# A change to a kernel

A Trainium2 kernel in Tile for eight cores. Each change is traced through the code before it is run; then its result is given, and at the end why.

## The inputs

From the reference program:

~~~python
kernel_name = 'mk_decoder_postln_d1_seqx_r2_634e94'
~~~

The reference program's inputs, by name, type and shape, before any split over the cores:

~~~text
x: bfloat16 [2, 2048, 512]
ctx_1024: bfloat16 [2, 77, 512]
L0_attn_qkv_w: bfloat16 [512, 1536]
L0_attn_qkv_b: bfloat16 [1536]
L0_attn_proj_w: bfloat16 [512, 512]
L0_attn_proj_b: bfloat16 [512]
L0_xattn_Wq: bfloat16 [512, 512]
L0_xattn_Wk: bfloat16 [512, 512]
L0_xattn_Wv: bfloat16 [512, 512]
L0_xattn_Wo: bfloat16 [512, 512]
L0_xattn_bo: bfloat16 [512]
L0_xattn_gx: bfloat16 [512]
L0_xattn_bx: bfloat16 [512]
L0_xattn_gl: bfloat16 [512]
L0_xattn_bl: bfloat16 [512]
L0_ffn_router_w: bfloat16 [8, 512]
L0_ffn_w1: bfloat16 [8, 512, 2048]
L0_ffn_b1: bfloat16 [8, 2048]
L0_ffn_w2: bfloat16 [8, 2048, 512]
L0_ffn_b2: bfloat16 [8, 512]
~~~

## The kernel

This version passes the check below. Parts that the changes do not touch are left out, as marked.

~~~python
import numpy as np
import ml_dtypes
import concourse.bass as bass
import concourse.mybir as mybir
from concourse.kernels.custom_comms.mesh import tile_mesh_allgather_device, tile_mesh_alltoall_device
F32, BF, F16, I32 = mybir.dt.float32, mybir.dt.bfloat16, mybir.dt.float16, mybir.dt.int32
ACT = mybir.ActivationFunctionType
OP = mybir.AluOpType
AX = mybir.AxisListType
SYNC = mybir.DependencyInfo(mybir.DependencyClass.Sync, mybir.DependencyReason.DATA)
GROUPS = [list(range(8))]
ALL = ("core_a", "core_b", "hbm")
EPS = 1e-5
SHIFT = 45.0
W = 516
CAP = 768
NB = CAP // 128
CAPA = 384
NA = CAPA // 128
# ... lines 20 to 28 left out
def kernel(tc, ins, outs):
    nc = tc.nc
    V, S, G, T = nc.vector, nc.scalar, nc.gpsimd, nc.tensor
    out_flat = outs[0][:, :, :].rearrange("b n d -> (b n) d")
    pid = nc.partition_id()
    g = pid % 4
    bt = pid // 4
    bt_v = nc.vector.partition_id() // 4
    def const(arr, name):
# ... lines 38 to 51 stand in the diff
    cfa[:, :, 1:9] = np.arange(8) - 8
    cfa[:, :, 9] = (np.arange(128) // 32) % 2 == 0
    cfa[:, :, 10] = (np.arange(128) // 32) % 2
    cfa[:, :, 11:19] = np.arange(8)
    for core in range(8):
        for r in range(2):
            cfa[core, :, 19 + 32 * r : 35 + 32 * r] = np.arange(16) < r * 8 + core
            cfa[core, :, 35 + 32 * r : 51 + 32 * r] = np.arange(16) == r * 8 + core
    c_cf = const(cfa, "c_cf")
    from contextlib import ExitStack
    with ExitStack() as es:
        P1 = es.enter_context(tc.sbuf_pool(name="p1", bufs=1))
        P2 = es.enter_context(tc.sbuf_pool(name="p2", bufs=2))
        PP = es.enter_context(tc.psum_pool(name="pp", bufs=1))
        DR = es.enter_context(tc.tile_pool(name="dr", bufs=1, space=bass.MemoryType.DRAM))
        xpool = ExitStack()
        PX = xpool.enter_context(tc.sbuf_pool(name="px", bufs=1))
        def ps_m(shape, dt=F32):
            return PP.tile(shape, dt, tag="m", bufs=2, name="ps_m")
        xin = []
        xsh = ins["x"][:, :, :].rearrange("o (q t p) d -> q p (o t) d", q=4, p=128)
        for q in range(4):
            xin.append(PX.tile([128, 4, 512], BF, tag=f"xin{q}", bufs=1, name=f"xin{q}"))
# ... lines 75 to 87 left out
        eid, io8 = cf[:, 0:1], cf[:, 1:9]
# ... lines 89 to 94 left out
        ones = P1.tile([128, 128], BF, name="ones")
# ... lines 96 to 98 left out
        idh = P1.tile([128, 128], F16, name="idh")
# ... lines 100 to 102 left out
        b1 = P1.tile([128, 16], F32, name="b1")
# ... lines 104 to 106 left out
        def qk_bias():
            pt = ps_m([128, 2], BF)
            T.transpose(pt[:], vq[:], idb[0:2, 0:2])
            V.tensor_copy(bqk32[:], pt[:])
        def small_vectors():
            pt = ps_m([128, 68], BF)
# ... lines 113 to 131 left out
        def kmat(name, key):
            t = (PX if name in ("wk", "wv") else P1).tile([128, 4, 512], BF, name=name)
            nc.sync.dma_start(t[:], ins[key][:, :].rearrange("(k p) n -> p k n", p=128))
            return t
        wk, wv = kmat("wk", "L0_xattn_Wk"), kmat("wv", "L0_xattn_Wv")
        wq, wo = kmat("wq", "L0_xattn_Wq"), kmat("wo", "L0_xattn_Wo")
# ... lines 138 to 145 stand in the diff
            p = vv.shape[0]
            y = P2.tile([p, n], F32, name="nt_y" + tag)
            t = P2.tile([p, n], F32, name="nt_t" + tag)
            V.tensor_scalar(y[:].bitcast(I32), vv.bitcast(I32), -0.5, 1597463007.0, op0=OP.mult, op1=OP.add)
            for _ in range(3):
                V.tensor_tensor(t[:], y[:], y[:], op=OP.mult)
                V.scalar_tensor_tensor(t[:], t[:], -0.5, vv, op0=OP.mult, op1=OP.mult)
                V.scalar_tensor_tensor(y[:], t[:], 1.5, y[:], op0=OP.add, op1=OP.mult)
            return y
        def stats(src, p, tag):
            st = P2.tile([p, 6], F32, name="st" + tag)
            mv = P2.tile([p, 2], F32, name="mv" + tag)
# ... lines 158 to 160 left out
        mhalf = P1.tile([128, 2], F32, name="mhalf")
        V.memset(mhalf[:], -0.5)
        def rs_pair(mv, p, tag):
            vv = P2.tile([p, 2], F32, name="vv" + tag)
            rs = P2.tile([p, 2], F32, name="rs" + tag)
# ... lines 166 to 184 left out
        def x_transpose(i, t2):
            pt = ps_m([128, 4, 256], BF)
# ... lines 187 to 209 left out
        class Fill:
            def __init__(self):
                self.q, self.now, self.due, self.pe, self.scale = [], 0, None, True, 1
            def add(self, gen, delay=0, pe=True):
                self.q.append((self.now + delay, pe, gen))
            def step(self, pe=True):
                self.now += 1
                ran = False
                while self.q:
                    start, first_pe, gen = self.q[0]
                    if self.due is None:
                        due, need = start, first_pe
                    else:
                        due, need = self.due, self.pe
                    if self.now < due or (need and not pe):
                        break
# ... lines 226 to 231 stand in the diff
                        self.due = None
                return ran
            def drain(self):
                while self.q:
                    self.step()
        fill, fill2 = Fill(), Fill()
        scores, probs, acc = {}, {}, {}
        chk = P1.tile([128, 96], F32, name="chk")
        def warm(n):
            w = PP.tile([128, 512], F32, tag="s", bufs=2, name="warm")
            for _ in range(n):
                T.matmul(w[:], ones[:], wide[:], start=True, stop=True)
        negmax, sel4 = {}, []
        def row_max(r):
# ... lines 246 to 250 left out
            for qt in range(4):
                for hp in range(2):
                    for h in range(2):
                        r0 = h * 64
                        m2 = P2.tile([128, 2], F32, name="m2")
# ... lines 256 to 263 left out
            pt = ps_m([4, 512], BF)
# ... lines 265 to 278 left out
        def s_exp(r, kc, hp):
            pt = PX.tile([128, 2, 512], BF, name="pt", bufs=6)
# ... lines 281 to 294 left out
        def finish(r):
            o, sm = acc.pop(r)
            if r < 3:
                ob = PX.tile([128, 512], F32, name="ob")
                V.tensor_copy(ob[:], o[:])
            else:
                ob = o
            tr = PX.tile([128, 512], F32, name="tr")
            V.transpose(tr[:], sm[:])
            rq = chk[:, r * 16 : r * 16 + 16]
            V.reciprocal(rq, tr[:].rearrange("p (j i) -> p j i", i=32)[:, :, 0])
            rx = PX.tile([128, 512], F32, name="rx")
            V.tensor_copy(rx[:].rearrange("p (j i) -> p j i", i=32), rq.unsqueeze(2).broadcast_to([128, 16, 32]))
            rc = PX.tile([128, 512], F32, name="rc")
            V.transpose(rc[:], rx[:])
            snd = P2.tile([128, 2, 4, 128], BF, name="snd")
            V.tensor_tensor(snd[:, 0].rearrange("p a b -> p (a b)"), ob[:], rc[:], op=OP.mult)
            V.tensor_copy(snd[:, 1], snd[:, 0])
            return snd[:].rearrange("p b q t -> p (b q) t")
        def attention(on_round):
# ... lines 315 to 319 left out
            for i, (r, kc) in enumerate(seq):
                for hp in range(2):
                    s_exp(r, kc, hp)
                    if hp == 0 and i > 0:
                        av_mm(*seq[i - 1], quiet=not ran)
                        ran = False
                        if kc == 0:
                            on_round(r - 1, finish(r - 1))
                    ran |= fill.step(pe=hp == 0 or i > 13)
                    ran |= fill2.step()
# ... lines 330 to 336 stand in the diff
        xpb = P1.tile([128, 4, 512], F32, name="xpb")
        bob = P1.tile([128, 512], F32, name="bob")
        bqc = P1.tile([128, 4], F32, name="bqc")
        def setup():
            small_vectors()
            mv = stats(ctx[:], 77, "c")
            vv = P2.tile([77, 1], F32, name="vvc")
            V.tensor_scalar(vv[:], mv[:, 1:2], 1.0, EPS, op0=OP.mult, op1=OP.add)
            rsc = P2.tile([77, 1], F32, name="rsc")
            G.tensor_tensor(rsc[:], vv[:], mhalf[0:77, 0:1], op=OP.pow)
            blb = PX.tile([128, 4], BF, name="blb")
# ... lines 348 to 354 left out
            pt = ps_m([128, 4, 128], BF)
# ... lines 356 to 385 left out
            p = ps_m([128, 4])
# ... lines 387 to 391 left out
        evs = P1.tile([128, 4, 8], F32, name="evs")
        agx = DR.tile([4, 8, 128, W], F16, name="agx")
        agf = DR.tile([4, 8, 128, 512], BF, name="agf")
        evo = P1.tile([128, 2], F32, name="evo")
        fins = [P1.tile([128, 512], BF, name=f"fin{r}") for r in range(4)]
# ... lines 397 to 408 stand in the diff
            rs = rs_pair(mv, 128, "a")
            z = P2.tile([128, 512], BF, name="z", bufs=1)
            V.tensor_scalar(z[:], res[:], mv[:, 0:1], rs[:, 1:2], op0=OP.subtract, op1=OP.mult)
# ... lines 412 to 434 stand in the diff
                xmT = []
                for par in range(2):
                    sq = PP.tile([128, 4, 77], F32, tag="s", bufs=2, name="sq")
                    for m in range(4):
                        T.matmul(sq[:, m], QT[64 * par : 64 * par + 64, m], KT[64 * par : 64 * par + 64, m], start=True, stop=True)
                    mq = P2.tile([128, 4], F32, name="mq")
                    V.tensor_reduce(mq[:], sq[:], op=OP.max, axis=AX.X)
                    mn = P2.tile([128, 4], BF, name="mn")
                    V.tensor_scalar(mn[:], mq[:], -1.0, None, op0=OP.mult)
                    st = PP.tile([4, 128], BF, tag="s", bufs=2, name="sqt")
                    T.transpose(st[:], mn[:], idb[:])
                    t = PX.tile([4, 128], BF, name="xmT", bufs=2)
                    V.tensor_copy(t[:], st[:])
                    xmT.append(t)
            for m in range(4):
                for par in range(2):
# ... lines 451 to 460 stand in the diff
                for m in range(4):
                    T.matmul(pa[:, m], pe[:, par, m], Vc[:, 2 * m + par], start=True, stop=True)
# ... lines 463 to 480 stand in the diff
            rs = rs_pair(mv, 128, "b")
            xx = P2.tile([128, W], F16, name="xx")
# ... lines 483 to 495 stand in the diff
            nm = P2.tile([128, 1], F32, name="nm")
            V.tensor_reduce(nm[:], lg[:], op=OP.max, axis=AX.X)
            nn = P2.tile([128, 1], F32, name="nn")
            V.tensor_scalar(nn[:], nm[:], -1.0, None, op0=OP.mult)
            eq = P2.tile([128, 8], F32, name="eq")
            V.tensor_scalar(eq[:], lg[:], nm[:], None, op0=OP.is_ge)
            V.tensor_tensor(eq[:], eq[:], io8, op=OP.mult)
            ev = P2.tile([128, 1], F32, name="ev")
            V.tensor_reduce(ev[:], eq[:], op=OP.min, axis=AX.X)
            V.tensor_scalar(ev[:], ev[:], 8.0, None, op0=OP.add)
# ... lines 506 to 512 stand in the diff
            V.reciprocal(se[:], se[:])
            V.tensor_copy(xx[:, 512:513], se[:])
            V.memset(xx[:, 513:W], 0.0)
            tile_mesh_allgather_device(tc, agx[r], xx[:], "R p f -> S R p f", replica_groups=GROUPS, stream="x")
            if r == 3:
                gelu_ready = P2.tile([1, 1], F32, name="gelu_ready")
# ... lines 519 to 524 stand in the diff
        V.memset(doneF[:], 0.0)
        def ranks(mk, m, n, tag):
            pp = ps_m([128, 2, m, n])
            T.matmul(pp[:, 0], tri, mk[:], start=True, stop=True)
            T.matmul(pp[:, 1], ones[:], mk[:], start=True, stop=True)
            tot = P1.tile([128, m, n + 1], F32, name="tot" + tag)
            V.memset(tot[:], -1.0)
            for i in range(m):
                V.tensor_tensor_scan(tot[:, i, 1 : n + 1], onesf[:, 0:n], pp[:, 1, i], -1.0, op0=OP.mult, op1=OP.add)
# ... lines 534 to 540 stand in the diff
            V.tensor_scalar(posi[:, 1], posi[:, 0], 127, None, op0=OP.bitwise_and)
            lo = P1.tile([128, n], F32, name="lo" + tag)
            V.tensor_copy(lo[:], posi[:, 1])
            lob = P1.tile([128, n], BF, name="lob" + tag)
            V.tensor_copy(lob[:], posi[:, 1])
            hi = P1.tile([128, n], F32, name="hi" + tag)
            V.tensor_tensor(hi[:], pos, lo[:], op=OP.subtract)
            rhs = P1.tile([128, n, nt + 1, nb], BF, name="rhs" + tag)
            for h in range(nb):
# ... lines 550 to 585 stand in the diff
        own = P1.tile([128, 2], I32, name="own")
        def route_early():
            ev2 = evs[:, 0:2].rearrange("p r R -> p (r R)")
            mk = P1.tile([128, 1, 16], BF, name="mka")
            V.tensor_scalar(mk[:, 0], ev2, eid, None, op0=OP.is_equal)
            yield 1
            pos = ranks(mk, 1, 16, "a")
# ... lines 593 to 599 stand in the diff
            e1 = PX.tile([128, 16, 8], BF, name="e1")
            io7 = cf[:, 11:19]
            V.tensor_tensor(e1[:], ev2.unsqueeze(2).broadcast_to([128, 16, 8]), io7.unsqueeze(1).broadcast_to([128, 16, 8]), op=OP.is_equal)
            yield 1
            pq = ps_m([128, 2, 16, 8])
            T.matmul(pq[:, 0], tri, e1[:], start=True, stop=True)
            T.matmul(pq[:, 1], ones[:], e1[:], start=True, stop=True)
            for r in range(2):
                eo = PX.tile([128, 8], F32, name=f"eo{r}")
                V.tensor_scalar(eo[:], io7, evo[:, r : r + 1], None, op0=OP.is_equal)
                m = [cf[:, 19 + 32 * r + 16 * i : 35 + 32 * r + 16 * i].unsqueeze(2).broadcast_to([128, 16, 8]) for i in range(2)]
                t1 = PX.tile([128, 16, 8], F32, name=f"t1{r}")
                V.tensor_tensor(t1[:], pq[:, 1], m[0], op=OP.mult)
                t2 = PX.tile([128, 16, 8], F32, name=f"t2{r}")
                V.tensor_tensor(t2[:], pq[:, 0], m[1], op=OP.mult)
                V.tensor_tensor(t1[:], t1[:], t2[:], op=OP.add)
                V.tensor_tensor(t1[:], t1[:], eo[:].unsqueeze(1).broadcast_to([128, 16, 8]), op=OP.mult)
                q = PX.tile([128, 1], F32, name=f"q{r}")
                V.tensor_reduce(q[:], t1[:].rearrange("p a b -> p (a b)"), op=OP.add, axis=AX.X)
                big = PX.tile([128, 1], F32, name=f"big{r}")
                V.tensor_scalar(big[:], q[:], CAPA + 0.5, 8192.0, op0=OP.is_ge, op1=OP.mult)
                V.scalar_tensor_tensor(q[:], evo[:, r : r + 1], float(CAPA), q[:], op0=OP.mult, op1=OP.add)
# ... lines 622 to 679 stand in the diff
            V.scalar_tensor_tensor(zz[:], py[:], pr[:], xg[:, 0:512], op0=OP.mult, op1=OP.add)
# ... lines 681 to 705 stand in the diff
        def store_round(r):
            yd = PM.tile([128, 8, 512], BF, name="yd", bufs=2)
# ... lines 708 to 720 stand in the diff
                    next(gen)
# ... lines 722 to 729 stand in the diff
                if group:
# ... lines 731 to 736 stand in the diff
            V.tensor_copy(pf[:], oall[:, :, NL + 1 : NL + 1 + NK])
# ... lines 738 to 747 stand in the diff
            V.tensor_reduce(cm[:], fl[:, 0], op=OP.max, axis=AX.X)
            ci = P1.tile([1, 1], I32, name="ci")
            V.tensor_copy(ci[:], cm[:])
            return ci
        def run(gen):
            for _ in gen:
                pass
        def redo_all():
            for r in range(4):
# ... lines 757 to 762 left out
                rcv = P2.tile([128, 8, 128], BF, name="rcv")
                tile_mesh_alltoall_device(tc, rcv[:], finish(r), replica_groups=GROUPS, stream="a")
                run(phase2(r, rcv, safe=True))
# ... lines 766 to 774 stand in the diff
            if r == 0:
                nc.sync.dma_start(w1[:], ins["L0_ffn_w1"][:, :, :].rearrange("o (k p) f -> p (o k) f", p=128))
                nc.sync.dma_start(w2[:], ins["L0_ffn_w2"][:, :, :].rearrange("o (k p) d -> p (o k) d", p=128))
            fill.add(phase2(r, rcv), 7, pe=False)
        NL = 3
        ET = mybir.EngineType
        with tc.manual_schedule(engines={ET.PE, ET.Activation, ET.DVE, ET.Pool}):
            warm(8)
            for t2 in range(2):
                x_transpose(0, t2)
            warm(4)
            qk_bias()
            proj_k(0)
# ... lines 788 to 813 stand in the diff
            with tc.If(code < 2) as few:
                with tc.sbuf_pool(name="pf", bufs=1) as PM:
# ... lines 816 to 822 stand in the diff
                    redo_all()
                with tc.sbuf_pool(name="pg", bufs=1) as PM:
                    redo_moe()
~~~

## The check

Each version is built for the chip and then run in the instruction-level simulator with its race detector on. The run must end, and the outputs must be finite and agree with the reference within bounds. A version can fail by a data race, a semaphore race, a deadlock, NaN or inf, wrong values, a read of memory that it has not written, or a refusal by the build. The simulator fills memory that was never written with NaN and refuses most reads of bytes that still belong to an earlier tile. Tile gives a tile its slot at its first write; tiles of one tag take their slots in the order in which the code first writes them, while other ready work may be reordered; a deadlock over slots is found when the kernel is built.

## Change 1, to the kernel above

~~~diff
--- before.py
+++ after.py
@@ -38,14 +38,12 @@
         return nc.inline_tensor(arr, name=name)
     eye = np.eye(128)
     c_idb = const(eye.astype(ml_dtypes.bfloat16), "c_idb")
-    agblk = np.array([r * 8 + b * 4 + q for b in range(2) for r in range(4) for q in range(4)])
     cba = np.zeros((128, 3, 128), np.float32)
     cba[:, 0] = np.triu(np.ones((128, 128)))
     cba[:, 1] = np.arange(128)[None]
-    cba[:, 2, 0:32] = agblk
+    cba[:, 2, 0:32] = np.arange(32)
     cba[:, 2, 32:64] = np.arange(128)[:, None]
-    cba[:, 2, 64:96] = np.arange(32)
-    cba[:, 2, 96:112] = np.arange(16)
+    cba[:, 2, 64:96] = np.array([b * 16 + r * 4 + q for r in range(4) for b in range(2) for q in range(4)])
     c_cb = const(cba.astype(ml_dtypes.bfloat16), "c_cb")
     cfa = np.zeros((8, 128, 83), np.float32)
     cfa[:, :, 0] = np.arange(8)[:, None]
@@ -138,8 +136,8 @@
         cb = P1.tile([128, 3, 128], BF, name="cb")
         nc.sync.dma_start(cb[:], c_cb[:, :, :])
         tri, io = cb[:, 0], cb[:, 1]
-        tabF = [cb[:, 2, 32 * c : 32 * c + 32] for c in range(3)]
-        tabA = [cb[:, 2, 96:112], cb[:, 2, 32:48]]
+        tabP = cb[:, 2, 0:96].rearrange("p (c n) -> p c n", c=3)
+        tabA = [cb[:, 2, 0:16], cb[:, 2, 32:48]]
         w1 = P1.tile([128, 4, 2048], BF, name="w1")
         w2 = P1.tile([128, 16, 512], BF, name="w2")
         def newton_rsqrt(vv, n, tag):
@@ -226,6 +224,7 @@
                     ran = True
                     try:
                         v = next(gen)
+                        v = v if isinstance(v, int) else v[0]
                         self.due, self.pe = self.now + abs(v) * self.scale, v > 0
                     except StopIteration:
                         self.q.pop(0)
@@ -330,7 +329,8 @@
                     if i + 1 < len(seq):
                         s_mm(*seq[i + 1], hp)
             av_mm(3, 15)
-            on_round(3, finish(3))
+            while fill2.q:
+                fill2.step()
         KT = P1.tile([128, 4, 77], BF, name="KT")
         Vc = P1.tile([77, 8, 65], BF, name="Vc")
         wqs = P1.tile([128, 4, 512], BF, name="wqs")
@@ -397,12 +397,12 @@
         def phase2(r, rcv, safe=False):
             rsel = P2.tile([128, 4, 128], BF, name="rsel")
             V.tensor_copy(rsel[:], rcv[:, bass.ds(bt_v * 4, 4), :])
-            yield 1
+            yield 1, 0.5, 0
             p = ps_m([128, 512])
             for R in range(4):
                 T.matmul(p[:], rsel[:, R], wp[:, R], start=(R == 0), stop=(R == 3))
                 if R == 1:
-                    yield 1
+                    yield 1, 0, 0.55
             res = P2.tile([128, 512], F32, name="res", bufs=1)
             V.tensor_tensor(res[:], p[:], xpb[:, r], op=OP.add)
             mv = stats(res[:], 128, "a")
@@ -412,23 +412,26 @@
             x1 = P2.tile([128, 512], F32, name="x1", bufs=1)
             V.tensor_scalar(x1[:], res[:], mv[:, 0:1], rs[:, 0:1], op0=OP.subtract, op1=OP.mult)
             G.tensor_tensor(x1[:], x1[:], bob[:], op=OP.add)
-            yield 3
+            yield 3, 3.3, 0.55
             pt = ps_m([128, 4, 128], BF)
             for k in range(4):
                 T.transpose(pt[:, k], z[:, k * 128 : (k + 1) * 128], idb[:])
             lT = P2.tile([128, 4, 128], BF, name="lT", bufs=1)
             V.tensor_copy(lT[:], pt[:])
-            yield 2
+            yield 2, 0.6, 0.3
             p = ps_m([128, 4, 128])
             for m in range(4):
                 for k in range(4):
                     T.matmul(p[:, m], wqs[:, k, m * 128 : (m + 1) * 128], lT[:, k], start=(k == 0), stop=(k == 3))
                 if m == 1:
-                    yield 1
+                    yield 1, 0, 0.55
             QT = P2.tile([128, 4, 128], BF, name="QT", bufs=1)
             for m in range(4):
                 V.tensor_scalar(QT[:, m], p[:, m], bqc[:, m : m + 1], None, op0=OP.add)
-            yield 2
+            yield 2, 0.7, 0.55
+            if r == 3 and not safe:
+                ready = P2.tile([1, 1], F32, name="exp_ready")
+                S.activation(ready[:], mhalf[0:1, 0:1], ACT.Exp)
             pe = P2.tile([77, 2, 4, 128], BF, name="pe", bufs=1)
             sx = [ps_m([77, 4, 128]) for _ in range(2)]
             if safe:
@@ -451,10 +454,10 @@
                     T.matmul(sx[par][:, m], KT[64 * par : 64 * par + 64, m], QT[64 * par : 64 * par + 64, m], start=True, stop=not safe)
                     if safe:
                         T.matmul(sx[par][:, m], sel4[0][0:4, m, 0:77], xmT[par][:], start=False, stop=True)
-            yield -1
+            yield -1, 0.1, 0.55
             for par in range(2):
                 S.activation(pe[:, par], sx[par][:], ACT.Exp, scale=0.125)
-            yield 3
+            yield 3, 1.3, 0
             an = P2.tile([128, 4, 2, 64], BF, name="an", bufs=1)
             for par in range(2):
                 pa = ps_m([128, 4, 65])
@@ -463,18 +466,18 @@
                 rx8 = chk[:, 64 + r * 8 + par * 4 : 68 + r * 8 + par * 4]
                 V.reciprocal(rx8, pa[:, :, 64])
                 V.tensor_tensor(an[:, :, par], pa[:, :, 0:64], rx8.unsqueeze(2).broadcast_to([128, 4, 64]), op=OP.mult)
-            yield 2
+            yield 2, 1.1, 0.4
             pt = ps_m([128, 4, 128], BF)
             for m in range(4):
                 T.transpose(pt[:, m], an[:, m].rearrange("p a d -> p (a d)"), idb[:])
             aT = P2.tile([128, 4, 128], BF, name="aT", bufs=1)
             V.tensor_copy(aT[:], pt[:])
-            yield 2
+            yield 2, 0.6, 0.3
             p = ps_m([128, 512])
             for m in range(4):
                 T.matmul(p[:], aT[:, m], wo[:, m], start=(m == 0), stop=(m == 3))
                 if m == 1:
-                    yield 1
+                    yield 1, 0, 0.55
             res2 = P2.tile([128, 512], F32, name="res2", bufs=1)
             V.tensor_tensor(res2[:], p[:], x1[:], op=OP.add)
             mv = stats(res2[:], 128, "b")
@@ -483,13 +486,13 @@
             V.tensor_scalar(xx[:, 0:512], res2[:], mv[:, 0:1], rs[:, 0:1], op0=OP.subtract, op1=OP.mult)
             fin = fins[r]
             V.tensor_scalar(fin[:], res2[:], mv[:, 0:1], rs[:, 1:2], op0=OP.subtract, op1=OP.mult)
-            yield 4
+            yield 4, 3.3, 0.55
             pt = ps_m([128, 4, 128], F16)
             for k in range(4):
                 T.transpose(pt[:, k], xx[:, k * 128 : (k + 1) * 128], idh[:])
             xr = P2.tile([128, 4, 128], F16, name="xr", bufs=1)
             V.tensor_copy(xr[:], pt[:])
-            yield 2
+            yield 2, 0.6, 0.3
             lg = ps_m([128, 8])
             for k in range(4):
                 T.matmul(lg[:], xr[:, k], rw[:, k], start=(k == 0), stop=(k == 3))
@@ -506,7 +509,7 @@
             if r < 2:
                 V.tensor_copy(evo[:, r : r + 1], ev[:])
             tile_mesh_allgather_device(tc, evs[:, r : r + 1].rearrange("p o r -> p r o"), ev[:], "R p f -> S p R f", replica_groups=GROUPS, stream="e")
-            yield -3
+            yield -3, 1.0, 0.1
             el = P2.tile([128, 8], F32, name="el")
             se = P2.tile([128, 1], F32, name="se")
             S.activation(el[:], lg[:], ACT.Exp, bias=nn[:], accum_out=se[:])
@@ -519,6 +522,7 @@
                 S.activation(gelu_ready[:], se[0:1, :], ACT.Gelu)
             if r == 1 and not safe:
                 fill2.add(route_early(), 4)
+                fill2.add(early_slots(), 26)
         onesf = P1.tile([128, 32], F32, name="onesf")
         V.memset(onesf[:], 1.0)
         doneF = P1.tile([128, 32], BF, name="doneF")
@@ -534,7 +538,7 @@
             pos = P1.tile([128, m, n], F32, name="pos" + tag)
             V.tensor_tensor(pos[:], pp[:, 0], tot[:, :, 0:n], op=OP.add)
             return pos
-        def slots(pos, val, n, nb, tab, tag, pool, step):
+        def slots(pos, val, n, nb, tab, tag, pool):
             nt = len(tab)
             posi = P1.tile([128, 2, n], I32, name="posi" + tag)
             V.tensor_copy(posi[:, 0], pos)
@@ -550,36 +554,21 @@
                 V.scalar_tensor_tensor(rhs[:, :, nt, h], hi[:], 128.0 * h, val, op0=OP.is_equal, op1=OP.mult)
             for c in range(nt):
                 V.tensor_tensor(rhs[:, :, c], rhs[:, :, nt], tab[c].unsqueeze(2).broadcast_to([128, n, nb]), op=OP.mult)
-            oh = pool.tile([128, n, 128], BF, tag="xin0" if tag == "a" else "ohb", bufs=1, name="oh" + tag)
-            if step:
-                ip = ps_m([128, nt + 1, nb])
-            for b0 in range(0, n, 8):
-                V.tensor_tensor(oh[:, b0 : b0 + 8], io.unsqueeze(1).broadcast_to([128, 8, 128]), lob[:, b0 : b0 + 8].unsqueeze(2).broadcast_to([128, 8, 128]), op=OP.is_equal)
-                if step:
-                    yield step
-                    for b in range(b0, b0 + 8):
-                        T.matmul(ip[:], oh[:, b], rhs[:, b], start=(b == 0), stop=(b == n - 1))
-            if not step:
-                yield 4
-                ip = ps_m([128, nt + 1, nb])
-                for b in range(n):
-                    T.matmul(ip[:], oh[:, b], rhs[:, b], start=(b == 0), stop=(b == n - 1))
+            oh = pool.tile([128, n, 128], BF, tag="xin0", bufs=1, name="oh" + tag)
+            for b0 in range(0, n, 4):
+                V.tensor_tensor(oh[:, b0 : b0 + 4], io.unsqueeze(1).broadcast_to([128, 4, 128]), lob[:, b0 : b0 + 4].unsqueeze(2).broadcast_to([128, 4, 128]), op=OP.is_equal)
+                yield 1
+            yield 1
+            ip = ps_m([128, nt + 1, nb])
+            for b in range(n):
+                T.matmul(ip[:], oh[:, b], rhs[:, b], start=(b == 0), stop=(b == n - 1))
             ixf = P1.tile([128, nt + 1, nb], F32, name="ixf" + tag)
             V.tensor_copy(ixf[:], ip[:])
             gi = P1.tile([128, nb], F32, name=f"gi{tag}{nb}")
             V.scalar_tensor_tensor(gi[:], ixf[:, 0], 128.0, ixf[:, 1], op0=OP.mult, op1=OP.add)
             gii = P1.tile([128, nb], I32, name=f"gii{tag}{nb}")
             V.tensor_copy(gii[:], gi[:])
-            oii = None
-            if nt == 3:
-                oi = P1.tile([128, nb], F32, name="oi" + tag)
-                V.scalar_tensor_tensor(oi[:], ixf[:, 2], 128.0, ixf[:, 1], op0=OP.mult, op1=OP.add)
-                ep = P1.tile([128, nb], F32, name="ep" + tag)
-                V.tensor_scalar(ep[:], ixf[:, 3], -8192.0, 8192.0, op0=OP.mult, op1=OP.add)
-                V.tensor_tensor(oi[:], oi[:], ep[:], op=OP.add)
-                oii = P1.tile([128, nb + 3], I32, name=f"oii{tag}{nb}")
-                V.tensor_copy(oii[:, 0:nb], oi[:])
-            return gii, oii
+            return gii
         agrows = agx[:].rearrange("r R p w -> (r R p) w")
         agy = DR.tile([8, CAPA, 512], BF, name="agy")
         early = [P1.tile([128, W], F16, name=f"xga{b}") for b in range(NA)]
@@ -593,7 +582,7 @@
             val = P1.tile([128, 16], F32, name="vala")
             V.scalar_tensor_tensor(val[:], pos[:, 0], float(CAPA), mk[:, 0], op0=OP.is_lt, op1=OP.mult)
             V.tensor_copy(doneF[:].rearrange("p (b r g) -> p r b g", b=2, r=4)[:, 0:2], val[:].rearrange("p (r b g) -> p r b g", r=2, b=2))
-            gii, _ = yield from slots(pos[:, 0], val[:], 16, NA, tabA, "a", PX, 0)
+            gii = yield from slots(pos[:, 0], val[:], 16, NA, tabA, "a", PX)
             for b in range(NA):
                 G.indirect_dma_start(early[b][:], None, agrows, bass.IndirectOffsetOnAxis(gii[:, b : b + 1], 0))
             yield 1
@@ -622,58 +611,135 @@
                 V.scalar_tensor_tensor(own[:, r : r + 1], q[:], -1.0, big[:], op0=OP.add, op1=OP.add)
             yield 1
         late = {}
-        NK = 3
-        def route_late(nb):
-            mk = P1.tile([128, 2, 32], BF, name="mkb")
-            V.tensor_scalar(mk[:, 0].rearrange("p (b r g) -> p r b g", b=2, r=4), evs[:].rearrange("p r (b g) -> p r b g", b=2), eid, None, op0=OP.is_equal)
-            V.tensor_tensor(mk[:, 1], mk[:, 0], doneF[:], op=OP.subtract)
-            yield 1
-            pos = ranks(mk, 2, 32, "b")
-            val = P1.tile([128, 32], F32, name="valb")
-            V.scalar_tensor_tensor(val[:], pos[:, 0], float(CAP), mk[:, 1], op0=OP.is_lt, op1=OP.mult)
-            gii, oii = yield from slots(pos[:, 1], val[:], 32, nb, tabF, "b", PM, 1)
-            cnt = P1.tile([128, NK], F32, name="cnt")
-            V.tensor_reduce(cnt[:, 0:1], val[:], op=OP.add, axis=AX.X)
-            t1 = P1.tile([128, 32], F32, name="t1b")
-            V.scalar_tensor_tensor(t1[:], pos[:, 0], float(CAP), doneF[:], op0=OP.is_ge, op1=OP.mult)
+        NK = 4
+        def slot_table(pos, n, tag, pool):
+            posi = pool.tile([128, 2, n], I32, name="posi" + tag)
+            V.tensor_copy(posi[:, 0], pos)
+            V.tensor_scalar(posi[:, 1], posi[:, 0], 127, None, op0=OP.bitwise_and)
+            lob = pool.tile([128, n], BF, name="lob" + tag)
+            V.tensor_copy(lob[:], posi[:, 1])
+            lo = pool.tile([128, n], F32, name="lo" + tag)
+            V.tensor_copy(lo[:], posi[:, 1])
+            hi = pool.tile([128, n], F32, name="hi" + tag)
+            V.tensor_tensor(hi[:], pos, lo[:], op=OP.subtract)
+            return lob, hi
+        def one_hot(oh, lob, b0, b1):
+            V.tensor_tensor(oh[:, b0:b1], io.unsqueeze(1).broadcast_to([128, b1 - b0, 128]), lob[:, b0:b1].unsqueeze(2).broadcast_to([128, b1 - b0, 128]), op=OP.is_equal)
+        def flat(ap):
+            return ap.rearrange("p (b r g) -> p r b g", b=2, r=4)
+        def route_late(nb, pool):
+            tag = f"b{nb}"
+            ev3 = evs[:, 0:3].rearrange("p r R -> p (r R)")
+            mk = pool.tile([128, 32], BF, name="mk" + tag)
+            V.tensor_scalar(mk[:, 0:24], ev3, eid, None, op0=OP.is_equal)
+            mk3 = mk[:, 0:24].rearrange("p (r b g) -> p r b g", r=3, b=2)
+            V.tensor_tensor(mk3, mk3, flat(doneF[:])[:, 0:3], op=OP.subtract)
+            yield 1, 0.2, 0
+            pp = ps_m([128, 2, 24])
+            T.matmul(pp[:, 0], tri, mk[:, 0:24], start=True, stop=True)
+            T.matmul(pp[:, 1], ones[:], mk[:, 0:24], start=True, stop=True)
+            tot = pool.tile([128, 34], F32, name="tot" + tag)
+            V.memset(tot[:, 0:1], -1.0)
+            V.tensor_tensor_scan(tot[:, 1:25], onesf[:, 0:24], pp[:, 1], -1.0, op0=OP.mult, op1=OP.add)
+            pos = pool.tile([128, 32], F32, name="pos" + tag)
+            V.tensor_tensor(pos[:, 0:24], pp[:, 0], tot[:, 0:24], op=OP.add)
+            lob, hi = slot_table(pos[:, 0:24], 24, tag, pool)
+            rhs = pool.tile([128, 32, 4, nb], BF, name="rhs" + tag)
+            for h in range(nb):
+                V.scalar_tensor_tensor(rhs[:, 0:24, 3, h], hi[:], 128.0 * h, mk[:, 0:24], op0=OP.is_equal, op1=OP.mult)
+            for c in range(3):
+                for r in range(3):
+                    V.tensor_tensor(rhs[:, 8 * r : 8 * r + 8, c], rhs[:, 8 * r : 8 * r + 8, 3], tabP[:, c, 8 * r : 8 * r + 8].unsqueeze(2).broadcast_to([128, 8, nb]), op=OP.mult)
+            oh = pool.tile([128, 32, 128], BF, name="oh" + tag)
+            yield 1, 0, 0.1
+            for b0 in range(0, 24, 4):
+                one_hot(oh, lob, b0, b0 + 4)
+                yield -1, 0.55, 0
+            yield "late"
+            m2 = pool.tile([128, 32], BF, name="m2" + tag)
+            V.tensor_scalar(mk[:, 24:32], evs[:, 3], eid, None, op0=OP.is_equal)
+            V.tensor_scalar(flat(m2[:]), evs[:].rearrange("p r (b g) -> p r b g", b=2), eid, None, op0=OP.is_equal)
+            pq = ps_m([128, 2, 40])
+            for i, w in enumerate((tri, ones[:])):
+                T.matmul(pq[:, i, 32:40], w, mk[:, 24:32], start=True, stop=True)
+                T.matmul(pq[:, i, 0:32], w, m2[:], start=True, stop=True)
+            V.tensor_tensor_scan(tot[:, 25:33], onesf[:, 0:8], pq[:, 1, 32:40], tot[:, 24:25], op0=OP.mult, op1=OP.add)
+            V.tensor_tensor(pos[:, 24:32], pq[:, 0, 32:40], tot[:, 24:32], op=OP.add)
+            lobl, hil = slot_table(pos[:, 24:32], 8, "l" + tag, pool)
+            totf = pool.tile([128, 33], F32, name="totf" + tag)
+            V.memset(totf[:, 0:1], -1.0)
+            V.tensor_tensor_scan(totf[:, 1:33], onesf[:], pq[:, 1, 0:32], -1.0, op0=OP.mult, op1=OP.add)
+            posf = pool.tile([128, 32], F32, name="posf" + tag)
+            V.tensor_tensor(posf[:], pq[:, 0, 0:32], totf[:, 0:32], op=OP.add)
+            one_hot(oh[:, 24:32], lobl, 0, 8)
+            kept = pool.tile([128, 32], BF, name="kept" + tag)
+            V.tensor_scalar(kept[:].rearrange("p (r b g) -> p r b g", r=4, b=2), flat(posf[:]), float(CAP), None, op0=OP.is_lt)
+            for h in range(nb):
+                V.scalar_tensor_tensor(rhs[:, 24:32, 3, h], hil[:], 128.0 * h, mk[:, 24:32], op0=OP.is_equal, op1=OP.mult)
+            for c in range(3):
+                V.tensor_tensor(rhs[:, 24:32, c], rhs[:, 24:32, 3], tabP[:, c, 24:32].unsqueeze(2).broadcast_to([128, 8, nb]), op=OP.mult)
+            rk = pool.tile([128, 32, 4 * nb], BF, name="rk" + tag)
+            V.tensor_tensor(rk[:], rhs[:].rearrange("p n c h -> p n (c h)"), kept[:].unsqueeze(2).broadcast_to([128, 32, 4 * nb]), op=OP.mult)
+            ip = ps_m([128, 4, nb])
+            for b in range(32):
+                T.matmul(ip[:].rearrange("p c h -> p (c h)"), oh[:, b], rk[:, b], start=(b == 0), stop=(b == 31))
+            ixf = pool.tile([128, 4, nb], F32, name="ixf" + tag)
+            V.tensor_copy(ixf[:], ip[:])
+            gii = P1.tile([128, nb], I32, name="gii" + tag)
+            V.scalar_tensor_tensor(gii[:], ixf[:, 0], 128.0, ixf[:, 1], op0=OP.mult, op1=OP.add)
+            xgs = []
+            for b in range(nb):
+                xg = pool.tile([128, W], F16, name=f"xgb{b}")
+                xgs.append(xg)
+            for b in range(NL if nb == NL + 1 else nb):
+                G.indirect_dma_start(xgs[b][:], None, agrows, bass.IndirectOffsetOnAxis(gii[:, b : b + 1], 0))
+            oi = pool.tile([128, nb], F32, name="oi" + tag)
+            V.scalar_tensor_tensor(oi[:], ixf[:, 2], 128.0, ixf[:, 1], op0=OP.mult, op1=OP.add)
+            ep = pool.tile([128, nb], F32, name="ep" + tag)
+            V.tensor_scalar(ep[:], ixf[:, 3], -8192.0, 8192.0, op0=OP.mult, op1=OP.add)
+            oii = pool.tile([128, nb + NK], I32, name="oii" + tag)
+            V.tensor_tensor(oii[:, 0:nb], oi[:], ep[:], op=OP.add)
+            cnt = pool.tile([128, NK], F32, name="cnt" + tag)
+            t1 = pool.tile([128, 32], F32, name="t1" + tag)
+            V.tensor_tensor(kept[:], kept[:], mk[:], op=OP.mult)
+            for i in range(2):
+                V.scalar_tensor_tensor(t1[:], pos[:], 128.0 * (NL + i), kept[:], op0=OP.is_ge, op1=OP.mult)
+                V.tensor_reduce(cnt[:, 2 + i : 3 + i], t1[:], op=OP.add, axis=AX.X)
+            V.scalar_tensor_tensor(t1[:], posf[:], float(CAP), doneF[:], op0=OP.is_ge, op1=OP.mult)
             V.tensor_reduce(cnt[:, 1:2], t1[:], op=OP.add, axis=AX.X)
-            t2 = P1.tile([128, 96], F32, name="t2b")
+            t2 = pool.tile([128, 96], F32, name="t2" + tag)
             V.tensor_scalar(t2[:], chk[:], 1e-30, None, op0=OP.is_ge)
             V.scalar_tensor_tensor(t2[:], chk[:], 1e26, t2[:], op0=OP.is_le, op1=OP.mult)
-            V.tensor_reduce(cnt[:, 2:3], t2[:], op=OP.add, axis=AX.X)
+            V.tensor_reduce(cnt[:, 0:1], t2[:], op=OP.add, axis=AX.X)
             V.tensor_copy(oii[:, nb : nb + NK], cnt[:])
-            xgs = []
-            for b in range(nb):
-                xg = PM.tile([128, W], F16, name=f"xgb{b}")
-                xgs.append(xg)
-            for b in range(min(nb, NL) if nb <= NL + 1 else nb):
-                G.indirect_dma_start(xgs[b][:], None, agrows, bass.IndirectOffsetOnAxis(gii[:, b : b + 1], 0))
             oall = P1.tile([128, 8, nb + NK], I32, name=f"oall{nb}")
             tile_mesh_allgather_device(tc, oall[:], oii[:], "R p f -> S p R f", replica_groups=GROUPS, stream="e")
-            late.update(gii=gii, oall=oall, xgs=xgs, pos=pos, val=val)
+            late.update(gii=gii, oall=oall, xgs=xgs)
+            yield 1, 0, 2.0
         def to_slots(xg, mT, j):
             pt = PP.tile([128, 4, 128], F16, tag="s", bufs=2, name="pxt")
             for k in range(4):
                 T.transpose(pt[:, k], xg[:, k * 128 : (k + 1) * 128], idh[:])
             V.tensor_copy(mT[:, :, j * 128 : (j + 1) * 128], pt[:])
-        def ffn_in(mT, hT, n, cut=4):
+        def ffn_in(mT, hT, n, cut):
             for f in range(16):
-                ph = PP.tile([128, n], F32, tag="s", bufs=2, name="ph")
+                if f % 2 == 0:
+                    ph = PP.tile([128, 2, 512], F32, tag="s", bufs=2, name="ph")
                 for k in range(4):
-                    T.matmul(ph[:], w1[:, k, f * 128 : (f + 1) * 128], mT[:, k], start=(k == 0), stop=(k == 3))
+                    T.matmul(ph[:, f % 2, 0:n], w1[:, k, f * 128 : (f + 1) * 128], mT[:, k], start=(k == 0), stop=(k == 3))
                     if k % cut == cut - 1 and k < 3:
-                        yield
-                S.activation(hT[:, f], ph[:], ACT.Gelu, bias=b1[:, f : f + 1])
-                yield
+                        yield cut * n / 1950
+                S.activation(hT[:, f], ph[:, f % 2, 0:n], ACT.Gelu, bias=b1[:, f : f + 1])
+                yield cut * n / 1950
         def ffn_out(hT, j, tag):
             py = PP.tile([128, 512], F32, tag=tag, name="py" + tag)
             T.matmul(py[:], ones[0:1, :], b2[:], start=True, stop=False)
             for f in range(16):
                 T.matmul(py[:], hT[:, f, j * 128 : (j + 1) * 128], w2[:, f], start=False, stop=(f == 15))
                 if f % 2 and f < 15:
-                    yield
+                    yield 0.53
             return py
-        def finish_rows(py, xg, use_pool):
+        def finish_rows(py, xg):
             pr = P2.tile([128, 1], F32, name="pr")
             V.tensor_copy(pr[:], xg[:, 512:513])
             zz = P2.tile([128, 512], F32, name="zz")
@@ -681,25 +747,28 @@
             mv = stats(zz[:], 128, "m")
             vv = P2.tile([128, 1], F32, name="vvm")
             V.tensor_scalar(vv[:], mv[:, 1:2], 1.0, EPS, op0=OP.mult, op1=OP.add)
-            if use_pool:
-                rs = P2.tile([128, 1], F32, name="rsm")
-                G.tensor_tensor(rs[:], vv[:], mhalf[:, 0:1], op=OP.pow)
-            else:
-                rs = newton_rsqrt(vv[:], 1, "m")
-            ro = P2.tile([128, 512], BF, name="ro")
-            V.tensor_scalar(ro[:], zz[:], mv[:, 0:1], rs[:, 0:1], op0=OP.subtract, op1=OP.mult)
-            return ro
-        def moe_early():
-            mT = PM.tile([128, 4, CAPA], F16, name="mTa")
-            for b in range(NA):
-                to_slots(early[b], mT, b)
+            rs = P2.tile([128, 1], F32, name="rsm")
+            G.tensor_tensor(rs[:], vv[:], mhalf[:, 0:1], op=OP.pow)
+            def last():
+                ro = PM.tile([128, 512], BF, name="ro", bufs=3)
+                V.tensor_scalar(ro[:], zz[:], mv[:, 0:1], rs[:, 0:1], op0=OP.subtract, op1=OP.mult)
+                return ro
+            return last
+        deferred = []
+        def moe_early(mT):
             hT = PM.tile([128, 16, CAPA], BF, name="hTa")
-            yield from ffn_in(mT, hT, CAPA, cut=2)
+            yield from ffn_in(mT, hT, CAPA, 2)
             for b in range(NA):
                 py = yield from ffn_out(hT, b, ("o", "sm")[b % 2])
-                ro = finish_rows(py, early[b], True)
+                last = finish_rows(py, early[b])
+                yield 0.53
+                ro = last()
+                deferred.append((b, ro))
+                yield 0
+        def send_early():
+            while deferred:
+                b, ro = deferred.pop(0)
                 tile_mesh_allgather_device(tc, agy[:, b * 128 : (b + 1) * 128], ro[:], "R p f -> S R p f", replica_groups=GROUPS, stream="y")
-                yield
         def collect_early():
             for r in range(2):
                 G.indirect_dma_start(fins[r][:], None, agy[:].rearrange("e s d -> (e s) d"), bass.IndirectOffsetOnAxis(own[:, r : r + 1], 0), bounds_check=8 * CAPA - 1, oob_is_err=False)
@@ -708,13 +777,15 @@
             tile_mesh_allgather_device(tc, yd[:], fins[r][:], "R p f -> S p R f", replica_groups=GROUPS, stream="f")
             for b in range(2):
                 nc.sync.dma_start(out_flat[b * 2048 + r * 512 : b * 2048 + r * 512 + 512, :].rearrange("(g p) d -> p g d", p=128), yd[:, b * 4 : b * 4 + 4])
-        def moe_block(b, group):
+        def block_in(b, pool):
+            mT = pool.tile([128, 4, 128], F16, name="mTb", bufs=2)
+            to_slots(late["xgs"][b], mT, 0)
+            hT = pool.tile([128, 16, 128], BF, name="hTb", bufs=2)
+            yield 0.3
+            yield from ffn_in(mT, hT, 128, 4)
+            return hT
+        def block_out(b, hT, group, pool):
             xg, oall = late["xgs"][b], late["oall"]
-            mT = PM.tile([128, 4, 128], F16, name="mTb", bufs=2)
-            to_slots(xg, mT, 0)
-            hT = PM.tile([128, 16, 128], BF, name="hTb", bufs=2)
-            for _ in ffn_in(mT, hT, 128):
-                pass
             gen = ffn_out(hT, 0, ("o", "sm")[b % 2])
             while True:
                 try:
@@ -722,8 +793,8 @@
                 except StopIteration as e:
                     py = e.value
                     break
-            ro = finish_rows(py, xg, False)
-            yr = PM.tile([128, 8, 512], BF, name="yr", bufs=2)
+            ro = finish_rows(py, xg)()
+            yr = pool.tile([128, 8, 512], BF, name="yr", bufs=2)
             tile_mesh_allgather_device(tc, yr[:], ro[:], "R p f -> S p R f", replica_groups=GROUPS, stream="y")
             for R in range(8):
                 sc = G.indirect_dma_start(out_flat, bass.IndirectOffsetOnAxis(oall[:, R, b : b + 1], 0), yr[:, R], None, bounds_check=4095, oob_is_err=False).ins
@@ -731,6 +802,25 @@
                     if b or R:
                         tc.declare_no_dep(sc, group=group, reason="rows of different slots differ")
                     tc.add_to_no_dep_group(group, sc)
+        def moe_late(blocks, group, pool):
+            nxt, done = None, {}
+            def drive(gen, b, n=None):
+                while n is None or n > 0:
+                    try:
+                        next(gen)
+                    except StopIteration as e:
+                        done[b] = e.value
+                        return
+                    n = None if n is None else n - 1
+            for i, b in enumerate(blocks):
+                gen = nxt or block_in(b, pool)
+                drive(gen, b)
+                if i + 1 < len(blocks):
+                    nxt = block_in(blocks[i + 1], pool)
+                    drive(nxt, blocks[i + 1], 5)
+                block_out(b, done[b], group, pool)
+                if i == 0:
+                    yield
         def redo_code():
             oall = late["oall"]
             pf = P1.tile([128, 8, NK], BF, name="pf")
@@ -738,10 +828,9 @@
             pk = ps_m([128, 8, NK])
             T.matmul(pk[:], ones[:], pf[:], start=True, stop=True)
             fl = P1.tile([1, 4, 8], F32, name="fl")
-            V.tensor_scalar(fl[:, 0], pk[0:1, :, 0], 128.0 * NL, None, op0=OP.is_gt)
-            V.tensor_scalar(fl[:, 1], pk[0:1, :, 0], 128.0 * NL + 128, 2.0, op0=OP.is_gt, op1=OP.mult)
-            V.tensor_scalar(fl[:, 2], pk[0:1, :, 1], 0.0, 2.0, op0=OP.is_gt, op1=OP.mult)
-            V.tensor_scalar(fl[:, 3], pk[0:1, :, 2], 128.0 * 96, 2.0, op0=OP.is_lt, op1=OP.mult)
+            V.tensor_scalar(fl[:, 0], pk[0:1, :, 0], 128.0 * 96, 2.0, op0=OP.is_lt, op1=OP.mult)
+            for i, w in ((1, 2.0), (2, 1.0), (3, 2.0)):
+                V.tensor_scalar(fl[:, i], pk[0:1, :, i], 0.0, w, op0=OP.is_gt, op1=OP.mult)
             V.tensor_tensor(fl[:, 0:2], fl[:, 0:2], fl[:, 2:4], op=OP.add)
             V.tensor_tensor(fl[:, 0], fl[:, 0], fl[:, 1], op=OP.add)
             cm = P1.tile([1, 1], F32, name="cm")
@@ -766,9 +855,22 @@
                 store_round(r)
         def redo_moe():
             V.memset(doneF[:], 0.0)
-            run(route_late(NB))
-            for b in range(NB):
-                moe_block(b, None)
+            run(route_late(NB, PM))
+            run(moe_late(range(NB), None, PM))
+        def merge(crit, work):
+            t = due = 0.0
+            for v in crit:
+                if isinstance(v, str):
+                    continue
+                _, lat, pe = v
+                t += pe
+                due = max(due, t + lat)
+                while t < due:
+                    c = next(work, None)
+                    if c is None:
+                        t = due
+                    else:
+                        t += c
         def on_round(r, snd):
             rcv = P2.tile([128, 8, 128], BF, name="rcv")
             tile_mesh_alltoall_device(tc, rcv[:], snd, replica_groups=GROUPS, stream="a")
@@ -788,26 +890,52 @@
             proj_q(0)
             for i in range(1, 4):
                 fill.add(qkv(i))
+            mTa = P1.tile([128, 4, CAPA], F16, name="mTa")
+            def early_slots():
+                for b in range(NA):
+                    pt = ps_m([128, 4, 128], F16)
+                    for k in range(4):
+                        T.transpose(pt[:, k], early[b][:, k * 128 : (k + 1) * 128], idh[:])
+                    V.tensor_copy(mTa[:, :, b * 128 : (b + 1) * 128], pt[:])
+                    yield 2
             fill.add(later_q(1, 2))
             fill.add(later_q(2, 4), 33)
             fill2.add(setup(), 18)
             attention(on_round)
+            assert not fill2.q
+            rcv = P2.tile([128, 8, 128], BF, name="rcv")
+            tile_mesh_alltoall_device(tc, rcv[:], finish(3), replica_groups=GROUPS, stream="a")
             xpool.close()
             mpool = ExitStack()
             PM = mpool.enter_context(tc.sbuf_pool(name="pm", bufs=1, reuse_waits="tile"))
-            fill.add(route_late(NL + 1))
-            fill.scale = 2
-            assert not fill2.q
-            for _ in moe_early():
-                fill.step()
-            fill.drain()
+            def chain():
+                for _, _, gen in fill.q:
+                    yield from gen
+                late_gen = route_late(NL + 1, PM)
+                for k, v in enumerate(late_gen):
+                    if k == 4:
+                        break
+                    yield v
+                yield 1, 3.0, 0
+                for k, v in enumerate(phase2(3, rcv)):
+                    yield v
+                    if k == 6:
+                        for v in late_gen:
+                            if v == "late":
+                                break
+                            yield v[0], 0, 0
+                send_early()
+                yield 1, 3.0, 0
+                yield from late_gen
+            work = moe_early(mTa)
+            merge(chain(), work)
+            run(work)
+            send_early()
             collect_early()
             for r in (2, 3, 0, 1):
                 store_round(r)
-            for b in range(NL):
-                moe_block(b, "scatter")
-                if b == 0:
-                    ci = redo_code()
+            for _ in moe_late(range(NL), "scatter", PM):
+                ci = redo_code()
             mpool.close()
         code = nc.values_load(ci[:], min_val=0, max_val=7)
         with tc.If(code > 0):
@@ -816,7 +944,7 @@
                     xg = PM.tile([128, W], F16, name="xgx")
                     G.indirect_dma_start(xg[:], None, agrows, bass.IndirectOffsetOnAxis(late["gii"][:, NL : NL + 1], 0))
                     late["xgs"][NL] = xg
-                    moe_block(NL, None)
+                    run(moe_late([NL], None, PM))
             with few.Else():
                 with tc.sbuf_pool(name="pa", bufs=1) as PX:
                     PM = PX
~~~

### Trace

**1. Hunks in order.**
- Constants: `cba[:, 2]` is reordered to round-major; `tabP` and `tabA` are re-sliced.
- `Fill.step` accepts tuples.
- `attention` drains `fill2`; `finish(3)` moves to the main body.
- `phase2` yields become triples; an `exp_ready` activation is added; `early_slots` is queued.
- `slots` loses `step` and `oii`, and one-hots go by four.
- `route_late` is rewritten with its tiles in `pool`; `NK` becomes 4.
- `ph` becomes `[128, 2, 512]` in PSUM tag "s".
- `finish_rows` is split; `ro` moves to `PM` with bufs=3; sends are deferred.
- `moe_block` becomes `block_in`/`block_out`/`moe_late`.
- `redo_code` flags are renumbered; `merge` and `chain` replace the old loop; `mTa` moves to P1.

**2. PSUM banks.** `ph` is 2 × 512 × 4 = 4096 B, two banks; with bufs=2, tag "s" takes four. `ps_m` tiles are at most 2 KiB, so "m" takes two; "o" and "sm" take one each: 4+2+2 = 8, which is all of PSUM. For f=0 the matmul fills half 0 and Gelu reads it. For f=1, half 1 is another bank, so that Gelu and this matmul do not share one. f=2 takes a new tile; f=15 ends the eighth. n=384 fits one 512-column bank.

**3. Index tables.** `agrows` is "(r R p)", so a row is (r·8+R)·128+p. Column 0 is `np.arange(32)` in r,R order; column 1 is p; column 2 is b·16+r·4+q listed r, b, q. The output row is b·2048+r·512+q·128+p, which is 128·(b·16+r·4+q)+p. For r=3, b=1, q=3 that is block 31. `tabA` holds 0..15 and p for two rounds, matching `ev2`. Everything is at most 127, exact in bf16.

**4. Ranks in `route_late`.** `mk3` (r b g) has `flat(doneF[:])[:, 0:3]` subtracted; `doneF` is stored (b r g), and `flat` permutes it. Round 2 reads the memset zeros. `tot[0] = -1`, the scan fills 1..24, and `pos[:, 0:24]` is an inclusive count plus the preceding total. The second scan writes 25..33 exclusive of 33, starting at `tot[:, 24:25]`. Is a per-partition initial legal? The Trainium skill lists `tensor_tensor_scan` among instructions carrying a pointer scalar, so the form exists. `tot[:, 33]` is never written and never read.

**5. Unwritten bytes.** `rhs[:, 0:24]` gets c=3, then c=0..2 over three rounds; `rhs[:, 24:32]` gets all four after "late". `oh` gets six groups of four, then 24:32. `mk[:, 24:32]` is written before use; `kept` covers 32. `oii` is written 0:nb and nb:nb+4, the whole tile. All of `ip`'s inputs are covered. `xgs[3]` is not gathered in the main path, and `moe_late(range(NL), ...)` uses only 0..2.

**6. Matmul flags.** In `pq`, four `start=True, stop=True` matmuls share one bank on disjoint columns. The skill says such a start clears bits, not data, and none accumulates afterwards. `ip` is a single group, b=0..31. Each Vector instruction takes one PSUM input: `pq` with `tot`, `onesf` with `pq`.

**7. Schedule by hand.** Taking 32 steps per round and no backlog, `phase2(1)` starts at 71 and ends at 99. `route_early` starts at 102, runs `ranks` at 103, `ip` at 108, `pq` at 110. `early_slots` starts at 124, with b=0,1,2 at 124, 126, 128. `phase2(2)` starts at 103: sx 113, exp 114, lg 128. Its tail stays in `fill.q`. Is anything lost? `while fill2.q: fill2.step()` completes the slots, and `for _, _, gen in fill.q` resumes the tail with triples. All fourteen `phase2` yields are triples, as `merge` needs.

**8. Slot deadlock on "m".** `sx` holds both slots from `yield -1` until Exp. Could a shifted `pq` or `pt` land between? It would stall PE, but `s_mm(*seq[i + 1], hp)` runs one kc ahead, so the following `s_exp` has its scores and ACT reaches the sx Exp without that PE work. No cycle. In `chain`, k==6 inserts only `one_hot` Vector work there, and `work` uses "s", "o", "sm". `lg` is followed first by its own resume.

**9. Generator control.** `late_gen` yields two triples, six one-hot triples, "late", then one triple. The break at k==4 has consumed one-hots 0, 4, 8; the inner loop performs 12, 16, 20 and stops at "late". The last part follows `phase2(3)`, after `evs[:, 3]`, `agx[3]` and the last `chk` columns (88..95) are issued. `late_gen` stays referenced, so the break does not close it.

**10. Deferred sends.** Three `ro` buffers serve NA=3 undelivered rows. `send_early` runs in the chain and again after `run(work)`, before `collect_early`; so `agy` is complete, and a fourth `ro` in `block_out` waits for an already issued send.

**11. `moe_late`.** `drive(..., 5)` performs `to_slots` plus f=0..3, finishing two whole `ph` tiles; `mTb` and `hTb` have two buffers. `block_out` uses o/sm, alternating. The single yield runs `redo_code` after block 0.

**12. `redo_code`.** Counter 0 is the range check, 1 capacity, 2 beyond 384, 3 beyond 512; the weights 2, 2, 1, 2 total at most 7, matching `max_val=7`. `pf` reads `NL + 1 : NL + 1 + NK`, columns 4..7 of 8.

**13. Overflow case.** `pos` is round-major while `posf` is batch-major. With `NB=6`, dropped tokens occupy slots, so an expert above 768 could lose kept rows in the redo. In the main path, `pos` past 384 or 512 is flagged. The average is 4096/8 = 512; the input's actual load is not printed. This is a real weakness, reached only on that load.

**14. Space.** P1 gains `mTa`, 3072 B, and loses the old late tables, of similar size. PM loses `mTa` and gains 3 × 1024 B of `ro` plus a few KiB of tables. The full sum cannot be formed, and growth is small. `finish(3)` still precedes `xpool.close()`, so its PX tiles are live.

**15. Weighing.** No certain fault appears. The riskiest new access is moe_early's read of `mTa`, closed by the `fill2` drain before `chain()` starts. Residual risk is an overloaded expert and unseen lines. The forecast is that the version passes.

Verdict before the run: it passes the check (chance of passing: 82 in 100).

### Result

The version passed the check.

## Why change 1 passed

A near version produced NaN or inf:

~~~text
concourse.bass_interp.WorkerFailure: Worker process crashed during simulation: 2 (exit code 1), 3 (exit code 1), 4 (exit code 1), 5 (exit code 1), 6 (exit code 1), 7 (exit code 1), 8 (exit code 1)
Worker 2 raised bass_rust.NonfiniteError: agy_220 has 4608 nan elements, 7.03125% of the runs that the gather moves
(The other workers' errors are in this exception's `raised`, and on stderr.)
~~~

From that version to this one:

~~~diff
--- before.py
+++ after.py
@@ -767,5 +767,6 @@
                 yield 0
         def send_early():
-            for b, ro in deferred:
+            while deferred:
+                b, ro = deferred.pop(0)
                 tile_mesh_allgather_device(tc, agy[:, b * 128 : (b + 1) * 128], ro[:], "R p f -> S R p f", replica_groups=GROUPS, stream="y")
         def collect_early():
@@ -930,4 +931,5 @@
             merge(chain(), work)
             run(work)
+            send_early()
             collect_early()
             for r in (2, 3, 0, 1):
~~~

Most fragile is the handing over of the early expert rows. `moe_early` only appends each `ro` to `deferred`; nothing reaches `agy` until `send_early()` runs. `chain` calls it once, after `phase2(3)`, and `merge` pulls `work` only as far as its time estimates go, so that call may find fewer than NA = 3 blocks. `run(work)` then produces the remaining blocks. The second `send_early()`, placed after `run(work)` and before `collect_early()`, sends them, and `deferred.pop(0)` keeps it from sending the first ones again.

The near version lacks exactly this: its only call was the one inside `chain`, and it looped over the list without emptying it. Its message, `agy_220 has 4608 nan elements, 7.03125% of the runs that the gather moves`, fits: a gather into `fins[r]` moves 128 × 512 = 65536 elements, and 4608 are 9 whole rows. The two versions differ only in this flush, so those 9 tokens' `own` indices point into a slot block of `agy` that the near version had not sent; the message names no block.

The deciding rule comes from the code and the message: every `agy` row that `own` can name must be written before `collect_early` gathers it. Three `ro` buffers can hold all three blocks of 128 rows unsent.

On a chip. No chip run of this version is shown, and a pass in the simulator leaves that open.

The trace in hindsight. The forecast was right. Step 10 decided it: it names both `send_early` calls and places the second after `run(work)` and before `collect_early`. Step 15 named the read of `mTa` as the riskiest access, while the near version's run points to `agy`.

Step 7 assumed no backlog in the fill queues and step 8 relied on `s_mm`, whose lines are left out; the pass settles that no slot deadlock was found here. Step 14 could not form the space sum; the build accepted it. Step 13's weakness stands in the passing version: with more than 768 tokens on one expert the redo could lose kept rows, and that load is not shown to have run.

To carry over. When results are queued for a later send and the producer is interleaved by an estimated schedule, check that a flush follows the producer's last item and precedes the reader, and that a repeated flush does not resend.
